# A change to a kernel

A Trainium2 kernel in Tile for eight cores. Each change is traced through the code before it is run; then its result is given, and at the end why.

## The inputs

From the reference program:

~~~python
kernel_name = 'mk_cond_seq_d1_seqx_r2_8215a7'
~~~

The reference program's inputs, by name, type and shape, before any split over the cores:

~~~text
x: bfloat16 [4, 1024, 512]
cond_1024: bfloat16 [4, 512]
L0_cond_g1: bfloat16 [1]
L0_cond_g2: bfloat16 [1]
L0_cond_gq: bfloat16 [1]
L0_cond_gk: bfloat16 [1]
L0_cond_Wqkv: bfloat16 [1536, 512]
L0_cond_bqkv: bfloat16 [1536]
L0_cond_Wproj: bfloat16 [512, 512]
L0_cond_bproj: bfloat16 [512]
L0_cond_Wfc1: bfloat16 [2048, 512]
L0_cond_bfc1: bfloat16 [2048]
L0_cond_Wfc2: bfloat16 [512, 2048]
L0_cond_bfc2: bfloat16 [512]
L0_cond_Wada: bfloat16 [3072, 512]
L0_cond_bada: bfloat16 [3072]
~~~

## The kernel

This version passes the check below.

~~~python
from contextlib import ExitStack
import concourse.bass as bass
import concourse.tile as tile
from concourse import mybir
from concourse.libnrt import (
    get_dma_mask_from_physical,
    logical_to_physical_core_id,
    PhysicalAddress,
)
from concourse.masks import make_identity
BF = mybir.dt.bfloat16
F32 = mybir.dt.float32
AF = mybir.ActivationFunctionType
ALU = mybir.AluOpType
I32 = mybir.dt.int32
ET = mybir.EngineType
D = 512
HD = 32
DM = 2048
T = 1024
CH = 256
NCH = 2
GROUPS = [list(range(8))]
def input_shard_spec() -> dict[str, tuple]:
    eight = ("core_a", "core_b", "hbm")
    return {"L0_cond_Wfc1": (eight, None), "L0_cond_Wfc2": (None, eight)}
def _bits(mask):
    return bin(mask).count("1")
def kernel(tc: tile.TileContext, ins: dict, outs: list) -> None:
    nc = tc.nc
    out = outs[0]
    x = ins["x"]
    cond = ins["cond_1024"]
    W = {k[len("L0_cond_"):]: v for k, v in ins.items() if k.startswith("L0_cond_")}
    pid = nc.partition_id()
    hh = pid % 2
    bb = pid // 2
    consts = tc.sbuf_pool(name="consts", bufs=1)
    sb = tc.sbuf_pool(name="sb", bufs=2)
    ps_sc = tc.psum_pool(name="ps_sc", bufs=2)
    ps_av = tc.psum_pool(name="ps_av", bufs=1)
    ps_m = tc.psum_pool(name="ps_m", bufs=2)
    with consts as cp, sb as sp, ps_sc as psc, ps_av as pav, ps_m as pm, nc.allow_low_precision(
        reason="bf16 storage"
    ):
        out_own = cp.tile([128, 4, D], BF, name="out_own")
        out_all = cp.tile([128, 8, 4, D], BF, name="out_all")
        w1T = cp.tile([128, 8, 4, 256], BF, name="w1T")
        w2T = cp.tile([128, 8, 2, D], BF, name="w2T")
        o_recv = [cp.tile([128, 2, CH], BF, name=f"o_recv{c}") for c in range(NCH)]
        o_send = [cp.tile([128, 2, CH], BF, name=f"o_send{c}") for c in range(NCH)]
        _body(tc, nc, locals())
def _body(tc, nc, env):
    g = dict(env)
    (cp, sp, psc, pav, pm) = (g["cp"], g["sp"], g["psc"], g["pav"], g["pm"])
    x, cond, W, out = g["x"], g["cond"], g["W"], g["out"]
    pid, hh, bb = g["pid"], g["hh"], g["bb"]
    w1T, w2T, o_recv, o_send, out_own, out_all = (
        g["w1T"], g["w2T"], g["o_recv"], g["o_send"], g["out_own"], g["out_all"])
    stack = ExitStack()
    stack2 = ExitStack()
    stack2.enter_context(tc.manual_schedule(engines={ET.PE, ET.Activation}))
    cc = stack.enter_context(tc.collective(
        replica_groups=GROUPS, shared_outs=[w1T[:], w2T[:]] + [t[:] for t in o_recv],
        sems=2 + NCH))
    w_sem, ex_sem = cc.sems[:2], cc.sems[2:2 + NCH]
    warm = cp.tile([128, 8], F32, name="warm")
    nc.vector.memset(warm[:], 0.0)
    nc.scalar.activation(warm[:], warm[:], AF.Tanh)
    c_r = cp.tile([4, 128], BF, name="c_r")
    nc.sync.dma_start(
        out=c_r[:], in_=cond[bass.ds(bb, 1), :].rearrange("o (t p) -> (o t) p", p=128))
    c_b = cp.tile([128, D], BF, name="c_b")
    vec = cp.tile([128, 128], BF, name="vec")
    nc.vector.memset(vec[:], 0.0)
    gsc = cp.tile([1, 3], BF, name="gsc")
    vecA = cp.tile([24, 128], BF, name="vecA")
    nc.scalar.dma_start(out=vecA[:], in_=W["bada"].rearrange("(t p) -> t p", p=128))
    g1_b = cp.tile([128, 1], BF, name="g1_b")
    nc.scalar.dma_start(
        out=g1_b[:], in_=W["g1"].rearrange("(o a) -> o a", o=1).broadcast_to([128, 1]))
    xv = x.rearrange("b (h t) d -> (b h) t d", h=2)
    xn = [cp.tile([128, 4, D], BF, name=f"xn{i}") for i in range(2)]
    for i in range(2):
        nc.sync.dma_start(
            out=xn[0][:, 2 * i:2 * i + 2, :],
            in_=xv[bass.ds(pid, 1), 256 * i:256 * i + 256].rearrange("o (n p) d -> p (o n) d", p=128))
        if i == 0:
            nc.sync.dma_start(out=c_b[:], in_=cond[bass.ds(bb, 1), :].broadcast_to([128, D]))
    wada = [cp.tile([128, 8, D], BF, name="wada0"), cp.tile([128, 16, D], BF, name="wada1")]
    wadv = W["Wada"].rearrange("(t p) d -> p t d", p=128)
    nc.scalar.dma_start(out=wada[0][:, 4:8, :], in_=wadv[:, 4:8, :])
    nc.sync.dma_start(out=wada[0][:, 0:4, :], in_=wadv[:, 0:4, :])
    nc.sync.dma_start(
        out=xn[1][:],
        in_=xv[bass.ds(bb * 2 + 1 - hh, 1)].rearrange("o (n p) d -> p (o n) d", p=128))
    wq = cp.tile([128, 6, D], BF, name="wq")
    wqv = W["Wqkv"].rearrange("(s h t p) d -> s h p t d", s=3, h=2, p=128)
    R_BQ, R_BPROJ, R_B1, R_B2 = 40, 44, 48, 64
    rowsv = lambda a: a.rearrange("(t p) -> t p", p=128)
    bqv = W["bqkv"].rearrange("(s h t p) -> s h t p", s=3, h=2, p=128)
    ident = cp.tile([128, 128], BF, name="ident")
    make_identity(nc, ident[:])
    for i, k in enumerate(("gq", "gk", "g2")):
        nc.gpsimd.dma_start(out=gsc[0:1, i:i + 1], in_=W[k].rearrange("(o a) -> o a", o=1))
    for s in range(2):
        nc.gpsimd.dma_start(
            out=vec[R_BQ + 2 * s:R_BQ + 2 * s + 2, :],
            in_=bqv[s][bass.ds(hh, 1)].rearrange("o t p -> (o t) p"))
    for s in (1, 0, 2):
        nc.sync.dma_start(
            out=wq[:, 2 * s:2 * s + 2, :],
            in_=wqv[s][bass.ds(hh, 1)].rearrange("o p t d -> p (o t) d"))
    bv_b = cp.tile([128, 256], BF, name="bv_b")
    nc.gpsimd.dma_start(
        out=bv_b[:],
        in_=bqv[2][bass.ds(hh, 1)].rearrange("o t p -> o (t p)").broadcast_to([128, 256]))
    nc.gpsimd.dma_start(out=vec[R_BPROJ:R_BPROJ + 4, :], in_=rowsv(W["bproj"]))
    nc.gpsimd.dma_start(out=vec[R_B1:R_B1 + 16, :], in_=rowsv(W["bfc1"]))
    nc.gpsimd.dma_start(out=vec[R_B2:R_B2 + 4, :], in_=rowsv(W["bfc2"]))
    w1n = cp.tile([128, 2, D], BF, name="w1n")
    w2n = cp.tile([128, 4, 256], BF, name="w2n")
    nc.sync.dma_start(out=w1n[:], in_=W["Wfc1"].rearrange("(t p) d -> p t d", p=128))
    nc.sync.dma_start(out=w2n[:], in_=W["Wfc2"].rearrange("(t p) f -> p t f", p=128))
    for i in range(4):
        nc.sync.dma_start(
            out=wada[1][:, 4 * i:4 * i + 4, :], in_=wadv[:, 8 + 4 * i:12 + 4 * i, :])
    wpn = cp.tile([128, 4, D], BF, name="wpn")
    wpv = W["Wproj"].rearrange("(t p) (h i) -> h p t i", p=128, h=2)
    nc.sync.dma_start(
        out=wpn[:, :, 0:256], in_=wpv[bass.ds(hh, 1)].rearrange("o p t i -> p (o t) i"))
    nc.sync.dma_start(
        out=wpn[:, :, 256:512], in_=wpv[bass.ds(1 - hh, 1)].rearrange("o p t i -> p (o t) i"))
    ones = cp.tile([128, 128], BF, name="ones")
    nc.vector.memset(ones[:], 1.0)
    blk = cp.tile([128, 4], BF, name="blk")
    nc.vector.memset(blk[:], 0.0)
    for r in range(4):
        nc.vector.memset(blk[32 * r:32 * r + 32, r:r + 1], 1.0)
    mhalf = cp.tile([128, 64], F32, name="mhalf")
    nc.vector.memset(mhalf[:], -0.5)
    wz = cp.tile([128, 512], BF, name="wz")
    nc.vector.memset(wz[:], 0.0)
    wps = pav.tile([128, 512], F32, name="wps", tag="po")
    for i in range(9):
        nc.tensor.matmul(wps[:], wz[:, 0:128], wz[:], start=True, stop=True)
    def big_ps(name, shape, dt):
        return psc.tile(shape, dt, name=name, tag="sc")
    def mis_ps(name, shape, dt):
        return pm.tile(shape, dt, name=name, tag="m")
    pc = mis_ps("pc", [128, 4], BF)
    nc.tensor.transpose(pc[:], c_r[:], ident[0:4, 0:4])
    cT = cp.tile([128, 4], F32, name="cT")
    nc.vector.tensor_copy(cT[:], pc[:])
    thT = cp.tile([128, 4], F32, name="thT")
    nc.scalar.activation(thT[:], cT[:], AF.Tanh, scale=0.5)
    nc.vector.tensor_scalar(thT[:], thT[:], 0.5, 0.5, ALU.mult, ALU.add)
    silT = cp.tile([128, 4], BF, name="silT")
    nc.vector.tensor_tensor(silT[:], thT[:], cT[:], ALU.mult)
    sil = cp.tile([128, D], F32, name="sil")
    nc.scalar.activation(sil[:], c_b[:], AF.Tanh, scale=0.5)
    nc.scalar.preload_act_table(AF.Sqrt)
    ada = cp.tile([128, 24], F32, name="ada")
    wadT = cp.tile([128, 2, 4, 512], BF, name="wadT", tag="hT")
    pada = pav.tile([128, 8], F32, name="pada", tag="psu")
    for hf in (1, 0):
        for d2 in range(2):
            pt = mis_ps("pt_wa", [128, 2, 512], BF)
            for e in range(2):
                for t in range(4):
                    dt = 2 * d2 + e
                    nc.tensor.transpose(
                        pt[:, e, t * 128:t * 128 + 128],
                        wada[0][:, 4 * hf + t, dt * 128:dt * 128 + 128], ident[:])
            nc.vector.tensor_copy(wadT[:, hf, 2 * d2:2 * d2 + 2, :], pt[:])
        for t in range(4):
            for dt in range(4):
                nc.tensor.matmul(
                    pada[:, 4 * hf + t:4 * hf + t + 1], wadT[:, hf, dt, t * 128:t * 128 + 128],
                    silT[:, dt:dt + 1], start=dt == 0, stop=dt == 3)
    def ada_rows(js):
        for j in js:
            jk = sp.tile([128, D], BF, name="jk")
            nc.vector.scalar_tensor_tensor(
                jk[:], wada[1][:, j - 8, :], 1.0, sil[:], ALU.mult, ALU.mult,
                accum_out=ada[:, j:j + 1])
    ssx = cp.tile([128, 8], F32, name="ssx")
    rsx = cp.tile([128, 8], F32, name="rsx")
    dg = cp.tile([128, 8, 128], BF, name="dg")
    for h in range(2):
        sl = slice(4 * h, 4 * h + 4)
        for i in range(4 * h, 4 * h + 4):
            junk = sp.tile([128, D], BF, name="junk")
            xi = xn[i // 4][:, i % 4, :]
            if i % 4 >= 2:
                nc.vector.scalar_tensor_tensor(
                    junk[:], xi, 1.0, xi, ALU.mult, ALU.mult, accum_out=ssx[:, i:i + 1])
            else:
                nc.scalar.activation(junk[:], xi, AF.Square, accum_out=ssx[:, i:i + 1])
        nc.scalar.activation(rsx[:, sl], ssx[:, sl], AF.Sqrt)
        nc.vector.tensor_scalar(rsx[:, sl], rsx[:, sl], 1e-12, None, ALU.max)
        nc.vector.reciprocal(rsx[:, sl], rsx[:, sl])
        for i in range(4 * h, 4 * h + 4):
            nc.vector.tensor_scalar(dg[:, i, :], ident[:], rsx[:, i:i + 1], None, ALU.mult)
    pva = mis_ps("pva", [128, 24], BF)
    nc.tensor.transpose(pva[:], vecA[:], ident[0:24, 0:24])
    bada = cp.tile([128, 24], F32, name="bada")
    nc.vector.tensor_copy(bada[:], pva[:])
    rD = float(D) ** 0.5
    sc1 = cp.tile([128, 4], F32, name="sc1")
    sc2 = cp.tile([128, 4], F32, name="sc2")
    def scales(s_t, off, g_):
        nc.vector.tensor_scalar(s_t[:], ada[:, off:off + 4], 1.0, rD, ALU.add, ALU.mult)
        nc.vector.tensor_scalar(s_t[:], s_t[:], g_, None, ALU.mult)
    nc.vector.tensor_tensor(ada[:, 0:8], pada[:], bada[:, 0:8], ALU.add)
    g1f = cp.tile([128, 1], F32, name="g1f")
    nc.vector.tensor_copy(g1f[:], g1_b[:])
    scales(sc1, 4, g1f[:])
    sh1 = ada[:, 0:4]
    wps = big_ps("wps2", [128, 512], F32)
    for i in range(6):
        nc.tensor.matmul(wps[:], wz[:, 0:128], wz[:], start=True, stop=True)
    wqT = cp.tile([128, 4, 768], BF, name="wqT")
    for dt in range(4):
        pt = mis_ps("pt_wq", [128, 768], BF)
        for j in (2, 3, 0, 1, 4, 5):
            nc.tensor.transpose(
                pt[:, 128 * j:128 * j + 128], wq[:, j, dt * 128:dt * 128 + 128], ident[:])
        if dt % 2 == 0:
            nc.vector.tensor_copy(wqT[:, dt, :], pt[:])
        else:
            nc.scalar.copy(wqT[:, dt, :], pt[:])
    hT = cp.tile([128, 4, T], BF, name="hT", tag="hT")
    for h in range(2):
        for d2 in range(2):
            if h == 0:
                pt = big_ps("pt_h", [128, 2, 512], F32)
                pts_ = [pt[:, 0], pt[:, 1]]
            elif d2 == 0:
                pts_ = [pav.tile([128, 512], F32, name="pt_h2", tag=t_)[:] for t_ in ("po", "psu")]
            else:
                pts_ = [mis_ps("pt_h3", [128, 512], F32)[:] for _ in range(2)]
            for e in range(2):
                dt = 2 * d2 + e
                for i in range(4):
                    nc.tensor.matmul(
                        pts_[e][:, i * 128:i * 128 + 128], xn[h][:, i, dt * 128:dt * 128 + 128],
                        dg[:, 4 * h + i, :], start=True, stop=True)
                if dt % 2 == 0:
                    nc.vector.tensor_scalar(
                        hT[:, dt, h * 512:h * 512 + 512], pts_[e], sc1[:, dt:dt + 1],
                        sh1[:, dt:dt + 1], ALU.mult, ALU.add)
                else:
                    nc.scalar.activation(
                        hT[:, dt, h * 512:h * 512 + 512], pts_[e], AF.Identity,
                        bias=sh1[:, dt:dt + 1], scale=sc1[:, dt:dt + 1])
    pv = mis_ps("pv", [128, 128], BF)
    nc.tensor.transpose(pv[:], vec[:], ident[:])
    vT = cp.tile([128, 128], F32, name="vT")
    nc.vector.tensor_copy(vT[:], pv[:])
    pg = mis_ps("pg", [128, 3], F32)
    nc.tensor.matmul(pg[:], ones[0:1, :], gsc[0:1, :], start=True, stop=True)
    gS = cp.tile([128, 3], F32, name="gS")
    nc.vector.tensor_copy(gS[:], pg[:])
    c_k = cp.tile([128, 1], F32, name="c_k")
    nc.vector.tensor_scalar(
        c_k[:], gS[:, 0:1], gS[:, 1:2], float(HD) ** 0.5, ALU.mult, ALU.mult)
    qkT = {}
    raw = {}
    sqs = {}
    pool_ins = []
    rnbs = {}
    v_sb = cp.tile([128, 8, 256], BF, name="v_sb")
    def rsqrt(dst, src, w):
        t = sp.tile([128, 64], F32, name="nt")[:, 0:w]
        nc.vector.tensor_scalar(
            t.bitcast(I32), src.bitcast(I32), 1, None, ALU.logical_shift_right)
        nc.vector.tensor_scalar(
            dst.bitcast(I32), t.bitcast(I32), -1, 0x5F3759DF, ALU.mult, ALU.add)
        for _ in range(3):
            nc.vector.tensor_tensor(t, dst, dst, ALU.mult)
            nc.vector.scalar_tensor_tensor(t, t, -0.5, src, ALU.mult, ALU.mult)
            nc.vector.scalar_tensor_tensor(dst, t, 1.5, dst, ALU.add, ALU.mult)
    def qk_mm(gr, s, h, mk):
        if h == 0:
            raw[s, gr] = cp.tile([128, T], BF, name=f"raw{s}{gr}", tag=f"raw{s}")
        pq = mk("pq", [128, 512], F32)
        for dt in range(4):
            nc.tensor.matmul(
                pq[:], wqT[:, dt, 256 * s + 128 * gr:256 * s + 128 * gr + 128],
                hT[:, dt, h * 512:h * 512 + 512], start=dt == 0, stop=dt == 3)
        bcol = vT[:, R_BQ + 2 * s + gr:R_BQ + 2 * s + gr + 1]
        sq = sp.tile([128, 512], BF, name="sq", bufs=4)
        rsl = raw[s, gr][:, h * 512:h * 512 + 512]
        if gr == 0:
            nc.scalar.activation(sq[:], pq[:], AF.Square, bias=bcol)
        nc.vector.tensor_scalar(rsl, pq[:], bcol, None, ALU.add)
        if gr == 1:
            pool_ins.append(nc.gpsimd.tensor_tensor(sq[:], rsl, rsl, ALU.mult))
        sqs[s, gr, h] = sq
    def qk_ss(gr):
        pss = mis_ps("pss", [128, 2, 8, 4], F32)
        for s in (1, 0):
            for i in range(8):
                nc.tensor.matmul(
                    pss[:, s, i, :], sqs[s, gr, i // 4][:, (i % 4) * 128:(i % 4) * 128 + 128],
                    blk[:], start=True, stop=True)
        ssq = cp.tile([128, 64], F32, name="ssq", tag="ssq")
        rn = cp.tile([128, 64], F32, name="rn", tag="rn")
        pssf = pss[:].rearrange("p s a b -> p (s a b)")
        if gr == 0:
            nc.scalar.activation(rn[:], pssf, AF.Sqrt)
            nc.vector.tensor_scalar(rn[:], rn[:], 1e-12, None, ALU.max)
            nc.vector.reciprocal(rn[:], rn[:])
        else:
            nc.vector.tensor_scalar(ssq[:], pssf, 1e-24, None, ALU.max)
            rsqrt(rn[:], ssq[:], 64)
        rnb = cp.tile([128, 2, 8, 4, HD], BF, name=f"rnb{gr}", tag="rnb")
        for s in (1, 0):
            dst = rnb[:, s].rearrange("p a b e -> p (a b) e")
            src = rn[:, 32 * s:32 * s + 32].unsqueeze(2).broadcast_to([128, 32, HD])
            if gr == 0 and s == 0:
                nc.scalar.copy(dst, src)
            else:
                nc.vector.tensor_copy(dst, src)
        rnbs[gr] = rnb
        for s in (0, 1):
            qkT[s, gr] = cp.tile([128, T], BF, name=f"qkT{s}{gr}")
    def qk_norm(gr, s, part, mk):
        tiles = [4 * part + i for i in range(4)] if s == 1 else [
            2 * part, 2 * part + 1, 4 + 2 * part, 5 + 2 * part]
        pb = mk("pb", [128, 2, 256], F32)
        for i, t in enumerate(tiles):
            nc.tensor.matmul(
                pb[:, i // 2, (i % 2) * 128:(i % 2) * 128 + 128],
                rnbs[gr][:, s, t].rearrange("p a e -> p (a e)"), ident[:], start=True, stop=True)
        view = lambda a: (
            a[:, part * 512:part * 512 + 512].rearrange("p (s t) -> p s t", s=2) if s == 1 else
            a[:].rearrange("p (s t) -> p s t", s=2)[:, :, part * CH:(part + 1) * CH])
        rsl, osl = view(raw[s, gr]), view(qkT[s, gr])
        if s == 1:
            return nc.vector.scalar_tensor_tensor(osl, rsl, c_k[:], pb[:], ALU.mult, ALU.mult)
        return nc.vector.tensor_tensor(osl, rsl, pb[:], ALU.mult)
    def v_part(i):
        pvv = mis_ps("pvv", [128, 2, 256], F32)
        for u in range(2):
            kt = 2 * i + u
            for dt in range(4):
                nc.tensor.matmul(
                    pvv[:, u, :], hT[:, dt, kt * 128:kt * 128 + 128], wqT[:, dt, 512:768],
                    start=dt == 0, stop=dt == 3 and i > 0)
            if i < 1:
                nc.tensor.matmul(
                    pvv[:, u, :], ones[0:1, :], bv_b[0:1, :], start=False, stop=True)
        if i < 1:
            nc.scalar.copy(v_sb[:, 2 * i:2 * i + 2, :], pvv[:])
        else:
            nc.vector.tensor_tensor(
                v_sb[:, 2 * i:2 * i + 2, :], pvv[:],
                bv_b[:].unsqueeze(1).broadcast_to([128, 2, 256]), ALU.add)
    incs = []
    def share(i):
        pt = mis_ps("pt_ws", [128, 1024], BF)
        for e in range(8):
            src = (w1n[:, e % 2, (e // 2) * 128:(e // 2) * 128 + 128] if i == 0 else
                   w2n[:, e % 4, (e // 4) * 128:(e // 4) * 128 + 128])
            nc.tensor.transpose(pt[:, e * 128:e * 128 + 128], src, ident[:])
        ws = cp.tile([128, 1024], BF, name=f"ws{i}")
        ins_ = nc.vector.tensor_copy(ws[:], pt[:])
        dst = (w1T, w2T)[i]
        incs.append(cc.remote_dma_broadcast_einops(
            dst[:].rearrange("p r a b -> p r (a b)"), ws[:],
            remote_sem=w_sem[i], repeat="R p f -> S p R f"))
        return ins_
    pts = {}
    acc = {}
    oos = {}
    def scores(n):
        c, gr, kt = n // 16, n // 8 % 2, n % 8
        qT = qkT[0, gr][:].rearrange("p (s t) -> p s t", s=2)[:, :, c * CH:(c + 1) * CH]
        kT = qkT[1, gr]
        scs = []
        for u in range(2):
            sc = big_ps("sc", [128, 2, 2, CH], F32)
            for w in range(2):
                r = 2 * u + w
                nc.tensor.matmul(
                    sc[:, w], kT[32 * r:32 * r + 32, kt * 128:kt * 128 + 128],
                    qT[32 * r:32 * r + 32], start=True, stop=True)
            scs.append(sc)
        return scs
    def av(n):
        c, gr, kt = n // 16, n // 8 % 2, n % 8
        if kt == 0:
            acc[0] = pav.tile([128, 2, CH], F32, name="po")
            acc[1] = pav.tile([128, 2, CH], F32, name="psu")
        po, psu = acc[0], acc[1]
        for r in range(4):
            nc.tensor.matmul(
                po[32 * r:32 * r + 32], v_sb[:, kt, gr * 128 + 32 * r:gr * 128 + 32 * r + 32],
                pts[n, r // 2][:, r % 2], start=kt == 0, stop=kt == 7,
                tile_position=(0, 32 * r))
        for r in range(4):
            nc.tensor.matmul(
                psu[32 * r:32 * r + 32], ones[:, 0:32],
                pts[n, r // 2][:, r % 2], start=kt == 0, stop=kt == 7,
                tile_position=(0, 32 * r))
        if kt == 7:
            rs = sp.tile([128, 2, CH], F32, name="rs")
            nc.scalar.activation(rs[:], psu[:], AF.Ln)
            nc.scalar.activation(rs[:], rs[:], AF.Exp, scale=-1.0)
            nc.vector.tensor_tensor(o_send[c][:, gr, :], po[:, 1, :], rs[:, 1, :], ALU.mult)
            oo = cp.tile([128, CH], BF, name=f"oo{c}{gr}")
            nc.vector.tensor_tensor(oo[:], po[:, 0, :], rs[:, 0, :], ALU.mult)
            oos[c, gr] = oo
    def step(n):
        if n < 32:
            scs = scores(n)
            for u in range(2):
                pts[n, u] = sp.tile([128, 2, 2, CH], BF, name="pt", bufs=6)
            nc.scalar.activation(pts[n, 0][:], scs[0][:], AF.Exp)
        if n > 0:
            av(n - 1)
        if n < 32:
            nc.scalar.activation(pts[n, 1][:], scs[1][:], AF.Exp)
    def send(c):
        for arm in tc.SwitchCoreId([mybir.EngineType.Pool], n=128):
            pa_ = PhysicalAddress.from_phys(int(arm) ^ 1)
            mask = get_dma_mask_from_physical(int(arm), int(arm) ^ 1)
            cc.remote_dma(
                o_recv[c][:], o_send[c][:], remote_sem=ex_sem[c], pid=pa_.pnc,
                routing_id=pa_.rid, dma_engine_mask=mask)
    def recv(c):
        cc.wait_inc(ex_sem[c], 16, acquire=[o_recv[c][:]])
    gb1 = cp.tile([128, 4], F32, name="gb1")
    gb2 = cp.tile([128, 4], F32, name="gb2")
    gm2b = cp.tile([128, D], F32, name="gm2b")
    sh2 = ada[:, 12:16]
    gm1 = ada[:, 8:12]
    gm2 = ada[:, 20:24]
    def ada_bias(a, b):
        nc.vector.tensor_tensor(ada[:, a:b], ada[:, a:b], bada[:, a:b], ALU.add)
    def late_ada():
        ada_bias(12, 24)
        scales(sc2, 16, gS[:, 2:3])
        nc.vector.tensor_tensor(gb2[:], gm2, vT[:, R_B2:R_B2 + 4], ALU.mult)
        gmb = cp.tile([128, 4], BF, name="gmb")
        nc.vector.tensor_copy(gmb[:], gm2)
        pb = mis_ps("pgm", [128, D], F32)
        for t in range(4):
            nc.tensor.matmul(
                pb[:, t * 128:t * 128 + 128], gmb[:, t:t + 1].broadcast_to([128, 128]), ident[:],
                start=True, stop=True)
        nc.vector.tensor_copy(gm2b[:], pb[:])
    wpT = cp.tile([128, 4, D], BF, name="wpT", tag="wq")
    xTb = cp.tile([128, 4, 512], BF, name="xTb", tag="xn1")
    def wp_part(it):
        pt = mis_ps("pt_wp", [128, 2, 512], BF)
        for e in range(2):
            for o in range(4):
                nc.tensor.transpose(
                    pt[:, e, o * 128:o * 128 + 128],
                    wpn[:, o, (2 * it + e) * 128:(2 * it + e) * 128 + 128], ident[:])
        return nc.vector.tensor_copy(wpT[:, 2 * it:2 * it + 2, :], pt[:])
    def x_part(dt):
        pt = mis_ps("pt_x", [128, 512], BF)
        for i in range(4):
            nc.tensor.transpose(
                pt[:, i * 128:i * 128 + 128], xn[0][:, i, dt * 128:dt * 128 + 128], ident[:])
        return nc.vector.tensor_copy(xTb[:, dt, :], pt[:])
    x2s, xss, sqs2, gls, us, rbs, rn2b = {}, {}, {}, {}, {}, {}, {}
    b1x = cp.tile([128, 16], F32, name="b1x")
    def shift_bias():
        sh2b = cp.tile([128, 4], BF, name="sh2b")
        nc.vector.tensor_copy(sh2b[:], sh2)
        pb = mis_ps("pb1", [128, 16], F32)
        for f in range(16):
            for dt in range(4):
                nc.tensor.matmul(
                    pb[:, f:f + 1], w1T[:, f // 2, dt, (f % 2) * 128:(f % 2) * 128 + 128],
                    sh2b[:, dt:dt + 1], start=dt == 0, stop=dt == 3)
        nc.vector.tensor_tensor(b1x[:], pb[:], vT[:, R_B1:R_B1 + 16], ALU.add)
    def proj_mm(c, o, pp, i):
        rhs = [oos[c, 0][:], oos[c, 1][:], o_recv[c][:, 0, :], o_recv[c][:, 1, :]]
        nc.tensor.matmul(
            pp, wpT[:, i, o * 128:o * 128 + 128], rhs[i], start=i == 0, stop=i == 3)
    def proj_out(c, o, pp):
        if o == 0:
            x2s[c] = cp.tile([128, 4, CH], BF, name=f"x2{c}")
            sqs2[c] = cp.tile([128, 4, CH], BF, name=f"sq2{c}", tag="sq2")
            xss[c] = cp.tile([128, 4, CH], BF, name=f"xs{c}", tag="xs")
        x2 = x2s[c]
        nc.vector.scalar_tensor_tensor(
            x2[:, o, :], pp, gm1[:, o:o + 1], xTb[:, o, c * CH:c * CH + CH],
            ALU.mult, ALU.add)
        nc.vector.tensor_scalar(xss[c][:, o, :], x2[:, o, :], sc2[:, o:o + 1], None, ALU.mult)
        eng = nc.gpsimd if c == 0 else nc.vector
        eng.tensor_tensor(sqs2[c][:, o, :], x2[:, o, :], x2[:, o, :], ALU.mult)
    def proj(c, o):
        pp = mis_ps("pp", [128, CH], F32)
        for i in range(4):
            proj_mm(c, o, pp[:], i)
        proj_out(c, o, pp[:])
    def norm2a(c):
        p2 = mis_ps("p2", [128, 2], F32)
        for i in range(2):
            for dt in range(4):
                nc.tensor.matmul(
                    p2[:, i:i + 1], sqs2[c][:, dt, i * 128:i * 128 + 128], ones[:, 0:1],
                    start=dt == 0, stop=dt == 3)
        ss2 = cp.tile([128, 2], F32, name=f"ss2{c}")
        nc.vector.tensor_scalar(ss2[:], p2[:], 1e-24, None, ALU.max)
        rn2 = cp.tile([128, 2], F32, name=f"rn2{c}")
        nc.gpsimd.tensor_tensor(rn2[:], ss2[:], mhalf[:, 0:2], ALU.pow)
        rn2b[c] = cp.tile([128, 2], BF, name=f"rn2b{c}")
        nc.vector.tensor_copy(rn2b[c][:], rn2[:])
    def norm2b(c):
        x2 = x2s[c]
        pb2 = mis_ps("pb2", [128, CH], F32)
        for i in range(2):
            nc.tensor.matmul(
                pb2[:, i * 128:i * 128 + 128], rn2b[c][:, i:i + 1].broadcast_to([128, 128]),
                ident[:], start=True, stop=True)
        rbs[c] = cp.tile([128, CH], F32, name=f"rb{c}", tag="rb")
        nc.vector.tensor_copy(rbs[c][:], pb2[:])
        for dt in range(4):
            nc.gpsimd.tensor_scalar(x2[:, dt, :], x2[:, dt, :], gb2[:, dt:dt + 1], None, ALU.add)
    def fc1_mm(c, f2, pfs):
        for e in range(2):
            f = 2 * f2 + e
            for dt in range(4):
                nc.tensor.matmul(
                    pfs[e], w1T[:, f // 2, dt, (f % 2) * 128:(f % 2) * 128 + 128],
                    xss[c][:, dt, :], start=dt == 0, stop=dt == 3)
    def rb_bc(c):
        return rbs[c][:].unsqueeze(1).broadcast_to([128, 2, CH])
    def gelu(c, f, src):
        nc.scalar.activation(gls[c][:, f, :], src, AF.Gelu_apprx_tanh, bias=b1x[:, f:f + 1])
    def fc1_0(f2):
        if f2 == 0:
            ugl = cp.tile([128, 2, 16, CH], BF, name="ugl0", tag="wada1")
            us[0], gls[0] = ugl[:, 0], ugl[:, 1]
        pf = mis_ps("pf", [128, 2, CH], F32)
        fc1_mm(0, f2, [pf[:, 0], pf[:, 1]])
        nc.vector.tensor_tensor(us[0][:, 2 * f2:2 * f2 + 2, :], pf[:], rb_bc(0), ALU.mult)
    def fc2(c, i, n0, n1):
        w = n1 - n0
        px = mis_ps("px", [128, w], BF)
        for dt in range(n0 // 128, n1 // 128):
            nc.tensor.transpose(
                px[:, dt * 128 - n0:dt * 128 - n0 + 128], x2s[c][:, dt, i * 128:i * 128 + 128],
                ident[:])
        pz = big_ps("pz", [128, w], F32)
        for f in range(16):
            nc.tensor.matmul(
                pz[:], gls[c][:, f, i * 128:i * 128 + 128], w2T[:, f // 2, f % 2, n0:n1],
                start=f == 0, stop=f == 15)
        zg = sp.tile([128, w], F32, name="zg", tag="zg")
        nc.vector.tensor_tensor(zg[:], pz[:], gm2b[:, n0:n1], ALU.mult)
        nc.vector.tensor_tensor(out_own[:, 2 * c + i, n0:n1], zg[:], px[:], ALU.add)
    outv = out.rearrange("b (h n p) d -> p (b h) n d", h=2, p=128)
    def gather(k, t0, nt, n0, n1, cc):
        out_sem = cc.sems
        sl = slice(t0, t0 + nt)
        cs = slice(n0, n1)
        for arm in tc.SwitchCoreId([mybir.EngineType.Pool], n=512):
            rank = arm.logical % 8
            me = int(arm) % 128
            dst = logical_to_physical_core_id(arm.logical - rank, arm.node_id_4)
            if rank:
                pa_ = PhysicalAddress.from_phys(dst, node_id=arm.node_id_4)
                cc.remote_dma(
                    out_all[:, rank, sl, cs], out_own[:, sl, cs], remote_sem=out_sem[k],
                    pid=pa_.pnc, routing_id=pa_.rid,
                    dma_engine_mask=get_dma_mask_from_physical(me, dst))
            else:
                n = sum(
                    _bits(get_dma_mask_from_physical(
                        logical_to_physical_core_id(arm.logical + r, arm.node_id_4), me))
                    for r in range(1, 8))
                cc.wait_inc(out_sem[k], n, acquire=[out_all[:]])
        nc.sync.dma_start(out=outv[:, 0, sl, cs], in_=out_own[:, sl, cs])
        for t in range(t0, t0 + nt):
            for i in range(2):
                rr = slice(1 + 4 * i, 5 + 3 * i)
                eng = nc.sync if k == 0 else (nc.sync, nc.scalar)[i]
                eng.dma_start(out=outv[:, rr, t, cs], in_=out_all[:, rr, t, cs])
    def memsets():
        with tc.issue_after(pool_ins[-1].ins):
            for r in range(1, 8):
                nc.gpsimd.memset(out_all[:, r], 0.0)
    def rows(after, js):
        with tc.issue_after(after.ins):
            ada_rows(js)
    def norms1():
        for a, b in ((1, 0), (0, 0), (1, 1), (0, 1)):
            last = qk_norm(1, a, b, mis_ps)
        memsets()
        with tc.issue_after(last.ins):
            nc.vector.tensor_scalar(sil[:], sil[:], 0.5, 0.5, ALU.mult, ALU.add)
            nc.vector.tensor_tensor(sil[:], sil[:], c_b[:], ALU.mult)
    def late_gate():
        ada_bias(8, 12)
        nc.vector.tensor_tensor(gb1[:], gm1, vT[:, R_BPROJ:R_BPROJ + 4], ALU.mult)
        for dt in range(4):
            nc.gpsimd.tensor_scalar(xTb[:, dt, :], xTb[:, dt, :], gb1[:, dt:dt + 1], None, ALU.add)
    sched = {
        0: [lambda: v_part(1)],
        1: [lambda: qk_mm(1, 1, 0, mis_ps)],
        2: [lambda: qk_mm(1, 1, 1, mis_ps)],
        3: [lambda: qk_mm(1, 0, 0, mis_ps)],
        4: [lambda: qk_mm(1, 0, 1, mis_ps), lambda: v_part(2)],
        5: [lambda: qk_ss(1)],
        6: [lambda: v_part(3)],
        7: [norms1],
        8: [lambda: rows(share(0), (8, 9))],
        9: [lambda: rows(share(1), (10, 11))],
        10: [lambda: rows(wp_part(0), (12, 13))],
        11: [lambda: rows(wp_part(1), (14, 15))],
        12: [lambda: rows(x_part(0), (16, 17))],
        13: [lambda: rows(x_part(1), (18, 19))],
        14: [lambda: rows(x_part(2), (20, 21))],
        15: [lambda: rows(x_part(3), (22, 23))],
        16: [late_gate, late_ada],
        19: [shift_bias],
        20: [lambda: proj(0, 0), lambda: proj(0, 1)],
        21: [lambda: proj(0, 2), lambda: proj(0, 3)],
        22: [lambda: norm2a(0)],
        23: [lambda: norm2b(0)],
    }
    for f2 in range(8):
        sched[24 + f2] = [lambda f2=f2: fc1_0(f2)]
    def steps(a, b):
        for n in range(a, b):
            step(n)
            for fn in sched.get(n, []):
                fn()
    for s_ in (1, 0):
        for h in range(2):
            qk_mm(0, s_, h, (big_ps, mis_ps)[h])
    qk_ss(0)
    nc.scalar.preload_act_table_set("natural_log_exp_and_others")
    v_part(0)
    qk_norm(0, 1, 0, big_ps)
    qk_norm(0, 0, 0, big_ps)
    qk_norm(0, 1, 1, mis_ps)
    qk_norm(0, 0, 1, mis_ps)
    steps(0, 18)
    send(0)
    recv(0)
    for i, t in enumerate((w1T, w2T)):
        cc.wait_inc(w_sem[i], incs[i], acquire=[t[:]])
    steps(18, 33)
    send(1)
    pps = [big_ps("pp1", [128, 2, 512], F32) for _ in range(2)]
    ppo = [pps[o // 2][:, o % 2, 0:CH] for o in range(4)]
    for o in range(4):
        for i in range(2):
            proj_mm(1, o, ppo[o], i)
    recv(1)
    for o in range(4):
        for i in range(2, 4):
            proj_mm(1, o, ppo[o], i)
        proj_out(1, o, ppo[o])
    for f in range(16):
        gelu(0, f, us[0][:, f, :])
    fc2(0, 0, 0, D)
    norm2a(1)
    fc2(0, 1, 0, D)
    norm2b(1)
    stack.close()
    cc2s = ExitStack()
    cc2 = cc2s.enter_context(tc.collective(
        replica_groups=GROUPS, shared_outs=[out_all[:]], sems=4))
    cc2.wait_entry_barrier(synchronizes=[out_all[:]])
    gather(0, 0, 2, 0, D, cc2)
    gls[1] = cp.tile([128, 16, CH], BF, name="gl1", tag="wada0")[:]
    u1 = {}
    def fc1_1(f2):
        pf = big_ps("pf1", [128, 2, CH], F32)
        fc1_mm(1, f2, [pf[:, 0], pf[:, 1]])
        u1[f2] = (pf, sp.tile([128, 2, CH], BF, name="u1", tag="pt", bufs=6))
    def fc1_1b(f2):
        pf, u = u1[f2]
        nc.vector.tensor_tensor(u[:], pf[:], rb_bc(1), ALU.mult)
        for e in range(2):
            gelu(1, 2 * f2 + e, u[:, e, :])
    for f2 in range(8):
        fc1_1(f2)
        fc1_1b(f2)
    fc2(1, 0, 0, D)
    gather(1, 2, 1, 0, D, cc2)
    fc2(1, 1, 0, 256)
    gather(2, 3, 1, 0, 256, cc2)
    fc2(1, 1, 256, D)
    gather(3, 3, 1, 256, D, cc2)
    cc2s.close()
    stack2.close()
~~~

## The check

Each version is built for the chip and then run in the instruction-level simulator with its race detector on. The run must end, and the outputs must be finite and agree with the reference within bounds. A version can fail by a data race, a semaphore race, a deadlock, NaN or inf, wrong values, a read of memory that it has not written, or a refusal by the build. The simulator fills memory that was never written with NaN and refuses most reads of bytes that still belong to an earlier tile. Tile gives a tile its slot at its first write; tiles of one tag take their slots in the order in which the code first writes them, while other ready work may be reordered; a deadlock over slots is found when the kernel is built. The race detector takes semaphore waits and drains, with what follows from them, as order. Queue order serves between TensorE's matmuls and transposes, except in the row-tile case below; on another engine it does not order a compute instruction's write after an earlier compute instruction's read, whatever the distance. It also counts as data races, when nothing orders them, two engines on one PSUM bank and 32-partition quadrant, reads included; two matmuls from different row tiles of one tiling mode into one bank and quadrant; and two Pool instructions in which different Q7 cores both read or both write the same 16 partitions, the cores being counted from each operand's start partition. A wait on an engine's compute instruction covers its earlier compute instructions. Most reads of SBUF or PSUM bytes last written under another tensor's name are refused, padding included.

## Change 1, to the kernel above

~~~diff
--- before.py
+++ after.py
@@ -173,6 +173,8 @@
                         pt[:, e, t * 128:t * 128 + 128],
                         wada[0][:, 4 * hf + t, dt * 128:dt * 128 + 128], ident[:])
             nc.vector.tensor_copy(wadT[:, hf, 2 * d2:2 * d2 + 2, :], pt[:])
+        for _ in range(4 if hf else 3):
+            nc.tensor.matmul(wps[:], wz[:, 0:128], wz[:], start=True, stop=True)
         for t in range(4):
             for dt in range(4):
                 nc.tensor.matmul(
@@ -180,7 +182,7 @@
                     silT[:, dt:dt + 1], start=dt == 0, stop=dt == 3)
     def ada_rows(js):
         for j in js:
-            jk = sp.tile([128, D], BF, name="jk")
+            jk = sp.tile([128, D], BF, name="jk", tag="junk")
             nc.vector.scalar_tensor_tensor(
                 jk[:], wada[1][:, j - 8, :], 1.0, sil[:], ALU.mult, ALU.mult,
                 accum_out=ada[:, j:j + 1])
@@ -217,21 +219,22 @@
     nc.vector.tensor_copy(g1f[:], g1_b[:])
     scales(sc1, 4, g1f[:])
     sh1 = ada[:, 0:4]
-    wps = big_ps("wps2", [128, 512], F32)
-    for i in range(6):
-        nc.tensor.matmul(wps[:], wz[:, 0:128], wz[:], start=True, stop=True)
     wqT = cp.tile([128, 4, 768], BF, name="wqT")
-    for dt in range(4):
-        pt = mis_ps("pt_wq", [128, 768], BF)
-        for j in (2, 3, 0, 1, 4, 5):
-            nc.tensor.transpose(
-                pt[:, 128 * j:128 * j + 128], wq[:, j, dt * 128:dt * 128 + 128], ident[:])
-        if dt % 2 == 0:
-            nc.vector.tensor_copy(wqT[:, dt, :], pt[:])
+    def wq_part(d2, js):
+        w = 128 * len(js)
+        pt = mis_ps("pt_wq", [128, 2, w], BF)
+        for e in range(2):
+            for u, j in enumerate(js):
+                nc.tensor.transpose(
+                    pt[:, e, 128 * u:128 * u + 128],
+                    wq[:, j, (2 * d2 + e) * 128:(2 * d2 + e) * 128 + 128], ident[:])
+        dst = wqT[:, 2 * d2:2 * d2 + 2, 128 * js[0]:128 * js[0] + w]
+        if d2 == 0:
+            nc.vector.tensor_copy(dst, pt[:])
         else:
-            nc.scalar.copy(wqT[:, dt, :], pt[:])
+            nc.scalar.copy(dst, pt[:])
     hT = cp.tile([128, 4, T], BF, name="hT", tag="hT")
-    for h in range(2):
+    def h_part(h):
         for d2 in range(2):
             if h == 0:
                 pt = big_ps("pt_h", [128, 2, 512], F32)
@@ -254,6 +257,10 @@
                     nc.scalar.activation(
                         hT[:, dt, h * 512:h * 512 + 512], pts_[e], AF.Identity,
                         bias=sh1[:, dt:dt + 1], scale=sc1[:, dt:dt + 1])
+    h_part(0)
+    for d2 in range(2):
+        wq_part(d2, (0, 1, 2, 3))
+    h_part(1)
     pv = mis_ps("pv", [128, 128], BF)
     nc.tensor.transpose(pv[:], vec[:], ident[:])
     vT = cp.tile([128, 128], F32, name="vT")
@@ -283,7 +290,7 @@
             nc.vector.scalar_tensor_tensor(dst, t, 1.5, dst, ALU.add, ALU.mult)
     def qk_mm(gr, s, h, mk):
         if h == 0:
-            raw[s, gr] = cp.tile([128, T], BF, name=f"raw{s}{gr}", tag=f"raw{s}")
+            raw[s, gr] = cp.tile([128, T], BF, name=f"raw{s}{gr}", tag=f"raw{s}{gr if s == 0 else 0}")
         pq = mk("pq", [128, 512], F32)
         for dt in range(4):
             nc.tensor.matmul(
@@ -470,16 +477,17 @@
         return nc.vector.tensor_copy(xTb[:, dt, :], pt[:])
     x2s, xss, sqs2, gls, us, rbs, rn2b = {}, {}, {}, {}, {}, {}, {}
     b1x = cp.tile([128, 16], F32, name="b1x")
-    def shift_bias():
-        sh2b = cp.tile([128, 4], BF, name="sh2b")
+    def shift_bias(h):
+        sh2b = cp.tile([128, 4], BF, name=f"sh2b{h}")
         nc.vector.tensor_copy(sh2b[:], sh2)
-        pb = mis_ps("pb1", [128, 16], F32)
-        for f in range(16):
+        pb = mis_ps("pb1", [128, 8], F32)
+        for f in range(8 * h, 8 * h + 8):
             for dt in range(4):
                 nc.tensor.matmul(
-                    pb[:, f:f + 1], w1T[:, f // 2, dt, (f % 2) * 128:(f % 2) * 128 + 128],
+                    pb[:, f % 8:f % 8 + 1], w1T[:, f // 2, dt, (f % 2) * 128:(f % 2) * 128 + 128],
                     sh2b[:, dt:dt + 1], start=dt == 0, stop=dt == 3)
-        nc.vector.tensor_tensor(b1x[:], pb[:], vT[:, R_B1:R_B1 + 16], ALU.add)
+        nc.vector.tensor_tensor(
+            b1x[:, 8 * h:8 * h + 8], pb[:], vT[:, R_B1 + 8 * h:R_B1 + 8 * h + 8], ALU.add)
     def proj_mm(c, o, pp, i):
         rhs = [oos[c, 0][:], oos[c, 1][:], o_recv[c][:, 0, :], o_recv[c][:, 1, :]]
         nc.tensor.matmul(
@@ -559,7 +567,7 @@
         nc.vector.tensor_tensor(zg[:], pz[:], gm2b[:, n0:n1], ALU.mult)
         nc.vector.tensor_tensor(out_own[:, 2 * c + i, n0:n1], zg[:], px[:], ALU.add)
     outv = out.rearrange("b (h n p) d -> p (b h) n d", h=2, p=128)
-    def gather(k, t0, nt, n0, n1, cc):
+    def gather(k, t0, nt, n0, n1, cc, own=None):
         out_sem = cc.sems
         sl = slice(t0, t0 + nt)
         cs = slice(n0, n1)
@@ -579,57 +587,57 @@
                         logical_to_physical_core_id(arm.logical + r, arm.node_id_4), me))
                     for r in range(1, 8))
                 cc.wait_inc(out_sem[k], n, acquire=[out_all[:]])
-        nc.sync.dma_start(out=outv[:, 0, sl, cs], in_=out_own[:, sl, cs])
-        for t in range(t0, t0 + nt):
-            for i in range(2):
-                rr = slice(1 + 4 * i, 5 + 3 * i)
-                eng = nc.sync if k == 0 else (nc.sync, nc.scalar)[i]
-                eng.dma_start(out=outv[:, rr, t, cs], in_=out_all[:, rr, t, cs])
-    def memsets():
-        with tc.issue_after(pool_ins[-1].ins):
-            for r in range(1, 8):
-                nc.gpsimd.memset(out_all[:, r], 0.0)
+        with tc.If(pid == 0):
+            if own is not None:
+                a, b = own
+                nc.scalar.dma_start(out=outv[:, 0, a:b, :], in_=out_own[:, a:b, :])
+            for t in range(t0, t0 + nt):
+                nc.sync.dma_start(out=outv[:, 1:8, t, cs], in_=out_all[:, 1:8, t, cs])
     def rows(after, js):
         with tc.issue_after(after.ins):
             ada_rows(js)
-    def norms1():
-        for a, b in ((1, 0), (0, 0), (1, 1), (0, 1)):
-            last = qk_norm(1, a, b, mis_ps)
-        memsets()
+    def sil_late():
+        last = qk_norm(1, 1, 1, mis_ps)
         with tc.issue_after(last.ins):
             nc.vector.tensor_scalar(sil[:], sil[:], 0.5, 0.5, ALU.mult, ALU.add)
             nc.vector.tensor_tensor(sil[:], sil[:], c_b[:], ALU.mult)
+    def idle_mm():
+        w_ = mis_ps("wi", [128, 512], F32)
+        nc.tensor.matmul(w_[:], wz[:, 0:128], wz[:], start=True, stop=True)
     def late_gate():
         ada_bias(8, 12)
         nc.vector.tensor_tensor(gb1[:], gm1, vT[:, R_BPROJ:R_BPROJ + 4], ALU.mult)
         for dt in range(4):
             nc.gpsimd.tensor_scalar(xTb[:, dt, :], xTb[:, dt, :], gb1[:, dt:dt + 1], None, ALU.add)
     sched = {
-        0: [lambda: v_part(1)],
+        0: [lambda: v_part(1), lambda: qk_norm(0, 1, 1, mis_ps)],
         1: [lambda: qk_mm(1, 1, 0, mis_ps)],
         2: [lambda: qk_mm(1, 1, 1, mis_ps)],
         3: [lambda: qk_mm(1, 0, 0, mis_ps)],
-        4: [lambda: qk_mm(1, 0, 1, mis_ps), lambda: v_part(2)],
+        4: [lambda: qk_mm(1, 0, 1, mis_ps), lambda: v_part(2), lambda: qk_norm(0, 0, 1, mis_ps)],
         5: [lambda: qk_ss(1)],
         6: [lambda: v_part(3)],
-        7: [norms1],
-        8: [lambda: rows(share(0), (8, 9))],
-        9: [lambda: rows(share(1), (10, 11))],
-        10: [lambda: rows(wp_part(0), (12, 13))],
-        11: [lambda: rows(wp_part(1), (14, 15))],
-        12: [lambda: rows(x_part(0), (16, 17))],
-        13: [lambda: rows(x_part(1), (18, 19))],
-        14: [lambda: rows(x_part(2), (20, 21))],
-        15: [lambda: rows(x_part(3), (22, 23))],
-        16: [late_gate, late_ada],
-        19: [shift_bias],
+        7: [lambda: qk_norm(1, 1, 0, mis_ps), lambda: qk_norm(1, 0, 0, mis_ps)],
+        8: [lambda: share(0)],
+        9: [sil_late, lambda: rows(share(1), (8, 9))],
+        10: [lambda: rows(wp_part(0), (10, 11))],
+        11: [lambda: rows(wp_part(1), (12, 13))],
+        12: [lambda: rows(x_part(0), (14, 15)), lambda: rows(x_part(1), (16, 17))],
+        13: [lambda: rows(x_part(2), (18, 19)), lambda: rows(x_part(3), (20, 21))],
+        14: [lambda: rows(qk_norm(1, 0, 1, mis_ps), (22, 23))],
+        15: [late_gate],
+        16: [late_ada],
+        17: [idle_mm],
+        18: [lambda: shift_bias(0)],
+        19: [lambda: shift_bias(1)],
         20: [lambda: proj(0, 0), lambda: proj(0, 1)],
         21: [lambda: proj(0, 2), lambda: proj(0, 3)],
-        22: [lambda: norm2a(0)],
-        23: [lambda: norm2b(0)],
+        22: [idle_mm],
+        23: [lambda: norm2a(0)],
+        24: [lambda: norm2b(0), lambda: fc1_0(0)],
     }
-    for f2 in range(8):
-        sched[24 + f2] = [lambda f2=f2: fc1_0(f2)]
+    for f2 in range(1, 6):
+        sched[25 + f2] = [lambda f2=f2: fc1_0(f2)]
     def steps(a, b):
         for n in range(a, b):
             step(n)
@@ -638,18 +646,18 @@
     for s_ in (1, 0):
         for h in range(2):
             qk_mm(0, s_, h, (big_ps, mis_ps)[h])
+    for d2 in range(2):
+        wq_part(d2, (4, 5))
     qk_ss(0)
     nc.scalar.preload_act_table_set("natural_log_exp_and_others")
     v_part(0)
     qk_norm(0, 1, 0, big_ps)
     qk_norm(0, 0, 0, big_ps)
-    qk_norm(0, 1, 1, mis_ps)
-    qk_norm(0, 0, 1, mis_ps)
     steps(0, 18)
     send(0)
-    recv(0)
     for i, t in enumerate((w1T, w2T)):
         cc.wait_inc(w_sem[i], incs[i], acquire=[t[:]])
+    recv(0)
     steps(18, 33)
     send(1)
     pps = [big_ps("pp1", [128, 2, 512], F32) for _ in range(2)]
@@ -657,6 +665,8 @@
     for o in range(4):
         for i in range(2):
             proj_mm(1, o, ppo[o], i)
+    for f2 in range(6, 8):
+        fc1_0(f2)
     recv(1)
     for o in range(4):
         for i in range(2, 4):
@@ -673,7 +683,7 @@
     cc2 = cc2s.enter_context(tc.collective(
         replica_groups=GROUPS, shared_outs=[out_all[:]], sems=4))
     cc2.wait_entry_barrier(synchronizes=[out_all[:]])
-    gather(0, 0, 2, 0, D, cc2)
+    gather(0, 0, 2, 0, D, cc2, (0, 2))
     gls[1] = cp.tile([128, 16, CH], BF, name="gl1", tag="wada0")[:]
     u1 = {}
     def fc1_1(f2):
@@ -689,10 +699,10 @@
         fc1_1(f2)
         fc1_1b(f2)
     fc2(1, 0, 0, D)
-    gather(1, 2, 1, 0, D, cc2)
+    gather(1, 2, 1, 0, D, cc2, (2, 3))
     fc2(1, 1, 0, 256)
     gather(2, 3, 1, 0, 256, cc2)
     fc2(1, 1, 256, D)
-    gather(3, 3, 1, 256, D, cc2)
+    gather(3, 3, 1, 256, D, cc2, (3, 4))
     cc2s.close()
     stack2.close()
~~~

### Trace

1. Hunks in the diff's order.
 - Ada loop: 4 then 3 filler matmuls into `wps` (tag `po`).
 - `jk` moves to tag `junk` (`sp`, 2 slots).
 - `wps2` goes. The `wqT` loop becomes `wq_part(d2, js)`, and the `hT` loop becomes `h_part(h)`, ordered h_part(0), wq 0..3, h_part(1). Wq 4,5 come before `qk_ss(0)`.
 - `raw` tags: s=1 keeps one shared tag `raw10`; s=0 gets `raw00` and `raw01`.
 - `shift_bias(h)` is split by 8 columns.
 - `gather` loses the unconditional stores and gains `tc.If(pid == 0)` and `own`; `memsets` goes.
 - `sched` is reordered, and `idle_mm` is new.
 - `recv(0)` follows the w_sem waits. `fc1_0(6..7)` moves after the first half of the c=1 projection.

2. Filler matmuls: does `start=True` clear `pada`'s groups? `wps` holds tag `po` and `pada` holds `psu`, each its own bank in `pav`. The PSUM page of the Trainium skill limits the clear to the output's bank. The next `po` tile is `pt_h2` in h_part(1), later on PE. No engine reads `wps`. Closed.

3. `jk` in tag `junk`: both are [128,512] BF, 1 KiB. The eight `junk` writes precede every `jk` in code, and neither is read, so a slot frees once its writer ends; an ACT write followed by a DVE `jk` is a tracked release. Space: two 1 KiB `jk` slots leave, `raw01` adds 2 KiB, and a second `sh2b` adds a few bytes. Growth is negligible.

4. `wq_part`: for js=(0,1,2,3), w=512, `pt` is 2·512·2 = 2048 B, one bank. The destination is `wqT[:, 0:2, 0:512]`, then `2:4`. For js=(4,5), w=256 and the columns are 512:768. `qk_mm` reads at most 256+128+128=512, all written. `v_part` reads 512:768, and its first call is after the second `wq_part` pair. `wpT` reuses tag `wq` from step 10, after the last `wq` transpose. Every column is written before use.

5. PE order with `h_part`: h=0 takes two `sc` slots, wq takes two `m` slots, h_part(1) takes `po`, `psu` and two `m`. ACT's code order is the hT odd tiles of h=0, the wq copy, then those of h=1, so each PE slot wait is on an earlier reader. `psu` waits for the DVE add that reads `pada`, issued before. Is there a cycle? `sc1`, `sh1` and `dg` all come from earlier code; none forms.

6. `raw` lifetimes. `raw[1,0]` is last read by `qk_norm(0,1,1)` at step 0; `raw[1,1]` is first written at step 1 in the same slot. `raw[0,1]` is first written at step 3, while `raw[0,0]` is read at step 4: this would cycle in one slot, but the tags are now `raw00` and `raw01`. `rnb` is shared: `rnb1` is written at step 5 by `qk_ss(1)`, and the last read of `rnb0` is at step 4. The order fits with no spare step.

7. Are `qkT` bytes written before `scores` reads them? K gr0 tiles 4..7 are written at step 0 and read from n=4. Q gr0 c=1 is written at step 4 and read at n=16. K gr1 0..3 and Q gr1 c=0 come at step 7, read at n=8. K gr1 4..7 comes at step 9, read at n=12. Q gr1 c=1 comes at step 14, read at n=24. All precede.

8. Ada rows. `sil_late` at step 9 rewrites `sil` before rows 8,9 are emitted; rows 10..11 come at step 10, 12..13 at 11, 14..17 at 12, 18..21 at 13, 22..23 at 14. `late_gate` at 15 needs 8:12; `late_ada` at 16 needs 12:24. `issue_after` edges point to earlier DVE instructions. `wada[1]` is read last at 14; `ugl0` takes its slot at 24. `xTb` is complete at 13, before `late_gate` modifies it.

9. `shift_bias`: h=0 writes b1x 0:8, h=1 writes 8:16, with `pb[:, f % 8]` in [128,8]. `sh2` is final at 16, and `w1T` is acquired before step 18. `gelu` reads only after both. `idle_mm` writes an unread `m` tile, and its release follows its own matmul.

10. Does moving `recv(0)` after the w waits deadlock? Every core issues both shares by step 9 and `send(0)` before any of these waits, and no share depends on a receive. `o_send[0]` is finished by `av(15)` in step 16. `proj(0,…)` at 20 follows `recv(0)`. Closed.

11. `fc1_0` timing: f2=0 at 24 after `norm2b(0)`, 1..5 at 26..30, 6..7 after `send(1)`. The open `pp1` groups hold `sc` banks, one group per bank, while `pf` uses `m`. `xss[1]` shares tag `xs` but is first written in `proj_out(1,0)`, after the reads by f2=6,7. `rbs[1]` likewise comes later, in `norm2b(1)`. All 16 columns of `us[0]` exist before the gelu loop. The running groups keep their bits.

12. `gather` without memsets: is unwritten `out_all` read? The load is now `out_all[:, 1:8, t, cs]` under `pid == 0`. On that core ranks 1..7 send their slices, and `cc.wait_inc(out_sem[k], n, acquire=[out_all[:]])` precedes the If. Slice 0 is never read. `w1T` is likewise filled only from other cores and acquired. The memsets' own ordering towards remote writes is no longer needed, since no local write remains.

13. Coverage: `own` gives (0,2), (2,3), (3,4) at full width; gather(2) omits it and gather(3) stores tile 3 after both column halves of `out_own` exist. Remote tiles are t=0,1; 2; 3 in two column halves. The [128,7,512] shape matches on both sides. Every row of core 0's output is stored.

14. Other cores now leave `out` untouched. Earlier they stored zeros and their own slice at row 0, which already could not match a reference, so their values are evidently not compared. Whether finiteness is looked at there is not printed. Whether `pid == 0` builds a runtime condition is also unseen; `tc.If` takes a register comparison. In the If, the ACT DMA waits on DVE's `out_own` and the SP DMAs on Pool's wait; remote sends do not depend on core 0's stores, so there is no cycle.

15. Weighing: no certain fault appears. The tightest places are the `raw`/`rnb` lifetimes, closed by the new tag `f"raw{s}{gr if s == 0 else 0}"`. The riskiest new access is the unmemset `out_all` read, closed by `tc.If(pid == 0)` with the acquire before it. The forecast is a pass, with residual doubt on the conditional and the unwritten outputs of the other cores.

Verdict before the run: it passes the check (chance of passing: 77 in 100).

### Result

The version passed the check.

## Why change 1 passed

A near version deadlocked:

~~~text
concourse.bass_interp.DeadlockException: Deadlock detected!
Tile rnb1_719 (needed by I-720, InstTensorCopy from kernel.py::332) is waiting for a slot of tag 'rnb' of pool 'consts' (bufs=1); all of that tag's slots are held by rnb0_495.
If the tiles on a line above must be live at the same time, raise bufs= for their tag or give some of them another tag.
Core 0, ins I-771, InstMatmult from kernel.py::341 deadlocked waiting for instruction I-720, InstTensorCopy from kernel.py::332 to complete in instruction I-771
Core 0, ins I-772, InstMatmult from kernel.py::341 deadlocked waiting for instruction I-720, InstTensorCopy from kernel.py::332 to complete in instruction I-772
[cut]
~~~

From that version to this one:

~~~diff
--- before.py
+++ after.py
@@ -615,5 +615,5 @@
         2: [lambda: qk_mm(1, 1, 1, mis_ps)],
         3: [lambda: qk_mm(1, 0, 0, mis_ps)],
-        4: [lambda: qk_mm(1, 0, 1, mis_ps), lambda: v_part(2)],
+        4: [lambda: qk_mm(1, 0, 1, mis_ps), lambda: v_part(2), lambda: qk_norm(0, 0, 1, mis_ps)],
         5: [lambda: qk_ss(1)],
         6: [lambda: v_part(3)],
@@ -625,6 +625,6 @@
         12: [lambda: rows(x_part(0), (14, 15)), lambda: rows(x_part(1), (16, 17))],
         13: [lambda: rows(x_part(2), (18, 19)), lambda: rows(x_part(3), (20, 21))],
-        14: [lambda: rows(qk_norm(0, 0, 1, mis_ps), (22, 23))],
-        15: [lambda: qk_norm(1, 0, 1, mis_ps), late_gate],
+        14: [lambda: rows(qk_norm(1, 0, 1, mis_ps), (22, 23))],
+        15: [late_gate],
         16: [late_ada],
         17: [idle_mm],
~~~

The version could most easily have broken on tag `rnb`, which has one slot in pool `consts`. `qk_ss(1)` at step 5 writes the second tile of that tag, `rnb1`, so every reader of `rnb0` must come, in the PE's code order, ahead of the first matmul that waits for `rnb1`; placing them all before step 5 ensures that. The readers are the matmuls in `qk_norm(0, …)`. The change moves two of those calls out of the prologue: `qk_norm(0, 1, 1, mis_ps)` goes to step 0 and `qk_norm(0, 0, 1, mis_ps)` to step 4, the step just before `qk_ss(1)`. The line that keeps it right is `4: [lambda: qk_mm(1, 0, 1, mis_ps), lambda: v_part(2), lambda: qk_norm(0, 0, 1, mis_ps)]`.

In the near version that call stood at step 14. `rnb1_719` then waited for the slot held by `rnb0_495`, and `rnb0` could not be released until matmuls coming later in the manually scheduled PE order. Ahead of those stand matmuls reading `rnb1`, which the message shows waiting for the copy I-720. That closes the cycle. That I-771 and I-772 belong to a `qk_norm(1, …)` call is likely; the message gives only their source line. The rule comes from the message and from Tile's slot order. The near version was not run past this deadlock, and no program reached a chip.

The trace in hindsight. The forecast was right. Step 6 decided it: it puts the last read of `rnb0` at step 4 and the write of `rnb1` at step 5, the pair that the near version reversed. Step 15 names these lifetimes but credits them to the `raw` tag alone.

False: step 15, "closed by the new tag `f"raw{s}{gr if s == 0 else 0}"`". That tag separates `raw00` from `raw01` only; `rnb` keeps one slot, and the placement of `qk_norm(0, 0, 1, mis_ps)` at step 4 closes it.

Step 14 rested on unprinted lines about the check on other cores' outputs and on how `tc.If(pid == 0)` is built. The pass settles both for the simulator.

Also false: step 14, "the SP DMAs on Pool's wait". `cc.wait_inc` as called here only announces a count and runs nothing on Pool; the loads of `out_all` after the switch wait for that count themselves.

Also false: step 12, "`w1T` is likewise filled only from other cores". `fc1_mm` reads all eight slots of `w1T` and no local instruction writes any of them, so a core's own slot is filled by its own broadcast. Neither slip changes the forecast.

To carry over. When a change delays calls that read a tile in a one-slot tag on a manually scheduled engine, list every reader of the old tile and check that all come before the first write of the next tile of that tag.
